# Image block: attention, Fourier magnitude-phase adaptive filtering, gated convolutions, output projection

A Trainium2 kernel in raw Bass, and a series of changes to it. Each change is traced through the code, then its result is given.

For each image five engine streams run a pipelined attention stage, a Fourier transform to magnitude and phase, a depthwise step, a per-pixel 3x3 filter stage, an inverse transform and a convolution stage. Most intermediates share one SBUF buffer, `AR`, in which later arrays reuse the bytes of earlier ones. In the filter stage, `c_sync` first moves `AC` into the row groups of `LOC` in two halves, counted by `s_local_moved[0]` and `s_local_moved[1]`. `filter_loop`, ahead of which `d_act` and `d_dve` await the first half, runs 56 steps per image for 52 values of `n`, eight unrolled, 44 in a `Fori` and four in a tail: `d_act` and `d_dve` build `LOCP` from `LOC`, `d_pe` makes logits, `d_pool` writes products into `PD`, and `d_dve` writes the filtered result into `FMP`. Only semaphores order the engines and the DMA moves against one another.

## The inputs

The reference program's inputs, by name, type and shape:

~~~text
x: float32 [32, 64, 128, 128]
L0_conv_W_Q: float32 [8, 64, 8]
L0_conv_W_K: float32 [8, 64, 8]
L0_conv_W_V: float32 [8, 64, 8]
L0_conv_W_O: float32 [64, 64]
L0_conv_ffn1_w: float32 [64, 64]
L0_conv_ffn1_b: float32 [64]
L0_conv_ffn2_w: float32 [64, 64]
L0_conv_ffn2_b: float32 [64]
L0_conv_g1: float32 [64]
L0_conv_b1: float32 [64]
L0_conv_g2: float32 [64]
L0_conv_b2: float32 [64]
L1_conv_norm1_g: float32 [64]
L1_conv_norm1_b: float32 [64]
L1_conv_fgn_l1_w: float32 [32, 128]
L1_conv_fgn_dw_w: float32 [32, 1, 3, 3]
L1_conv_fgn_gc_w: float32 [32, 32]
L1_conv_fgn_gc_b: float32 [32]
L1_conv_fgn_head_w: float32 [1152, 32]
L1_conv_fgn_head_b: float32 [1152]
L1_conv_norm2_g: float32 [64]
L1_conv_norm2_b: float32 [64]
L1_conv_ffn1_w: float32 [128, 64]
L1_conv_ffn_dw_w: float32 [128, 1, 3, 3]
L1_conv_se1_w: float32 [32, 128]
L1_conv_se1_b: float32 [32]
L1_conv_se2_w: float32 [128, 32]
L1_conv_se2_b: float32 [128]
L1_conv_ffn2_w: float32 [64, 128]
L1_conv_ffn2_b: float32 [64]
~~~

## The kernel

This version passes the check below. Parts that the changes do not touch are left out, as marked.

~~~python
from contextlib import ExitStack
import concourse.bass as bass
from concourse import mybir
F32 = mybir.dt.float32
F32R = mybir.dt.float32r
ALU = mybir.AluOpType
ACT = mybir.ActivationFunctionType
X = mybir.AxisListType.X
P = 128
C = 64
H = W = 128
KX = W // 2 + 1
KG = 33
NH, HD = 8, 8
RPC = 4
CH = RPC * W
NCH = (H // 2) // RPC
NY = 32
FG = 32
NQ = 4
QY = H // NQ
KR = 5
NK = KX // KR
FN = KR * QY
T9 = 9
PI = 3.1415925025939941
HALF_PI = 1.5707963267948966
TINY = 1e-30
SET_LN_EXP = 6
SET_SIGMOID = 2
HEAD_W1H2, HEAD_B1, HEAD_B2, HEAD_W1H1, HEAD_W2H1 = 0, FG, FG + 1, 2 * FG, 3 * FG
HEAD_GROUPS = (HEAD_W1H2, HEAD_W1H1, HEAD_W2H1)
VECS = ["g1", "b1", "f1b", "f2b", "g2", "b2", "n1g", "n1b", "n2g", "n2b", "ob", "gcb", "se2b",
        "se1b", "gate_mul", "gate_add", "minus_b2", "eps", "half_pi", "three", "tiny_mag", "pi", "se2b3", "f2c"]
NLOADED = VECS.index("eps")
def build(nc, x, vec, tabs, wqkv, wo, f1t, f2, l1t, dwt, gct, head, head_b, w1t, d9, se1t, se2t, w2t, ones, out):
    n_img = x.shape[0]
    ctx = ExitStack()
    with ctx:
        def sb(name, n, parts=P, dtype=F32):
            return ctx.enter_context(nc.sbuf_tensor(name, [parts, n], dtype))
        def sem(name):
            return ctx.enter_context(nc.semaphore(name))
        TB = sb("tables", 3 * P + 130 + 3 * 256 + P)
        o = [0]
        def tab(n):
            o[0] += n
            return TB[:, o[0] - n:o[0]]
        IDN, CEN, ONE = tab(P), tab(P), tab(P)
        DFTW = tab(130)
        DRE, DIM = tab(256), tab(256)
        ICS = tab(256)
        IFW = tab(P)
        V = sb("vectors", len(VECS))
        WQ = sb("w_qkv", 3 * 2 * C)
        WO = sb("w_o", P)
        W1 = sb("w_ffn1", P)
        W2 = sb("w_ffn2", P)
        LW = sb("w_local", NQ * P)
        DW = sb("w_dw", T9)
        GC = sb("w_gate", P)
        HW = sb("w_head", T9 * P)
        NEGI = sb("neg_identity", P, dtype=F32R)
        CW1 = sb("w_conv1", T9 * P, dtype=F32R)
        CW2 = sb("w_conv2", T9 * P, dtype=F32R)
        PR = sb("parts", T9 * P + 2 * FN + 4 * FN, dtype=F32R)
        SE1 = sb("w_se1", FG)
        SE2 = sb("w_se2", P, FG)
        WF = sb("w_out", 2 * P)
        SM = sb("small", 64)
        XC = sb("x_chan", NCH * CH)
        AR = sb("arena", 35844)
        PS = ctx.enter_context(nc.psum_tensor("ps", [P, 8, 512], F32))
        def vec_of(name, parts=P):
            i = VECS.index(name)
            return V[0:parts, i:i + 1]
        def area(off, n):
            return AR[:, off:off + n]
        XP1 = area(0, 8192)
        o[0] = 8192
        def part(n):
            o[0] += n
            return area(o[0] - n, n)
        PROD = part(RPC * 2 * 512)
        PV = [part(RPC * 2 * 512) for _ in range(2)]
        QS = [part(RPC * 384) for _ in range(2)]
        XN = [part(CH) for _ in range(4)]
        SC, EX, PB, OS, Y0, Y1 = (part(CH) for _ in range(6))
        SQ = [part(CH) for _ in range(3)]
        RS = [part(CH) for _ in range(3)]
        XH = [part(CH) for _ in range(3)]
        XT = part(CH)
        MX, SU, RI = part(C), part(C), part(C)
        AF = area(8192, 2 * KG * P)
        RE, IM, MG, TT = (area(16640 + i * KG * H, KG * H) for i in range(4))
        MPW = H + 2
        MP = area(0, (KX + 2) * MPW)
        LPW = QY + 2
        LP = area(8710, (KX + 2) * LPW)
        AC, UU = area(31200, KX * QY), area(13068, KX * QY)
        LOC = area(16640, NQ * KX * QY)
        HWG = PR[:, 0:T9 * P]
        MXF = [PR[:, T9 * P + i * FN:T9 * P + (i + 1) * FN] for i in range(2)]
        LOCP = [PR[:, T9 * P + (2 + i) * FN:T9 * P + (3 + i) * FN] for i in range(4)]
        FMP = area(24960, KX * H)
        PD = [area(8710 + i * T9 * FN, T9 * FN) for i in range(4)]
        EE = [area(14470, T9 * FN), area(33280, T9 * FN)]
        DEN = [area(15910 + i * FN, FN) for i in range(2)]
        RDN = [area(34720 + i * FN, FN) for i in range(4)]
        LSUM, GMUL = SM[:, 40:45], SM[:, 45:46]
        FM2, FP2 = area(0, KG * H), area(4224, KG * H)
        SN, CO = area(8448, KG * H), area(12672, KG * H)
        ZA, ZB = area(16896, C * P), area(25088, C * P)
        BF = area(0, C * P)
        XPW = W + 2
        XP = area(0, (H + 2) * XPW)
        HID = area(16900, H * W)
        o[0] = 33284
        SQE = part(CH)
        RSE = SQE
        XNE = [part(CH) for _ in range(2)]
        XW = [PR[:, i * 6 * XPW:(i + 1) * 6 * XPW] for i in range(2)]
        UE = [part(CH) for _ in range(2)]
        OB = [area(i * CH, CH) for i in range(2)]
        WS = area(2 * CH, 2 * P)
        SUMH = SM[:, 8:8 + NY]
        D9 = area(0, T9 * P)
        W9 = area(T9 * P, T9 * P)
        W1D = area(2 * T9 * P, P)
        WN = area((2 * T9 + 1) * P, P)
        s_x_loaded = sem("s_x_loaded")
# ... lines 132 to 179 left out
        s_phase_den = sem("s_phase_den")
        s_mag_done = sem("s_mag_done")
        s_half_tan = sem("s_half_tan")
        s_half_angle = sem("s_half_angle")
# ... lines 184 to 186 left out
        s_borders_zeroed = sem("s_borders_zeroed")
        s_phase_done = sem("s_phase_done")
        s_spectrum_padded = sem("s_spectrum_padded")
        s_local_copied = sem("s_local_copied")
# ... lines 191 to 254 left out
        s_written = [sem(f"s_written{i}") for i in range(2)]
        s_local_moved = [sem(f"s_local_moved{i}") for i in range(2)]
        def bank(b, n=512, off=0):
            return PS[:, b, off:off + n]
        lay3 = lambda a, n: a.rearrange("p (a b) -> p a b", b=n)
        def later(n, least=1):
            return not isinstance(n, int) or n >= least
        SUM_FIRST, SUM_THEN = (0, 1), (2, 3)
        QKV_BANK = (2, 3, 0, 2)
        def a_pe(pe, im, k, u, live):
            qk, _, at, ff, nm, tr = live
            if qk:
                if isinstance(k, int) and k == 0:
                    pe.wait_ge(s_x_loaded, (im + 1) * (NCH * 16))
                if later(k):
# ... lines 270 to 274 left out
            if qk:
                pe.wait_ge(s_square1, im * NCH + k + 1)
                if ff and (not isinstance(k, int) or k >= 4):
                    pe.wait_ge(s_ln2, im * NCH + k - 3)
                pe.matmul(bank(1), ONE, SQ[0], start=True, stop=True).then_inc(s_var1, 1)
# ... lines 280 to 299 left out
            def sum_values(rows):
                pvv = PV[u % 2].rearrange("p (m r c) -> p r m c", r=RPC, m=NH)
                for r in rows:
                    for m in range(NH // 2):
                        i = pe.matmul(bank(4, W, r * W), pvv[:, r, m], IDN, start=(r == 0 and m == 0),
                                      stop=(r == RPC - 1 and m == NH // 2 - 1), skip_group_check=True)
                return i
# ... lines 307 to 334 left out
            if at:
# ... lines 336 to 339 left out
                pe.matmul(bank(5), IDN, XN[(u - 2) % 4], start=False, stop=True).then_inc(s_attn_projected, 1)
        def rstd(act, im, k, src, dst, var, last_read, ln, done):
            act.wait_ge(var, im * NCH + k + 1)
            if later(k):
                act.wait_ge(last_read, im * NCH + k)
            act.activation(dst, src, ACT.Ln, bias=vec_of("eps")).then_inc(ln, 1)
            act.wait_ge(ln, im * NCH + k + 1)
            act.activation(dst, dst, ACT.Exp, scale=-0.5).then_inc(done, 1)
# ... lines 348 to 376 left out
            def take_qkv(rows):
                qsv = QS[u % 2].rearrange("p (j r c) -> p r j c", j=3, r=RPC)
                for r in rows:
                    act.wait_ge(s_qkv_made, im * (NCH * RPC) + RPC * k + r + 1)
                    act.activation(qsv[:, r], bank(QKV_BANK[r], 384).rearrange("p (j c) -> p j c", j=3),
                                   ACT.Copy).then_inc(s_qkv_copied, 1)
# ... lines 383 to 460 left out
        def a_pool(pool, im, k, u, live):
            if live[1]:
# ... lines 463 to 477 left out
                pool.tensor_tensor(tile_[:, 0:n], tile_[:, 0:n], tile_[:, n:2 * n], ALU.add).then_inc(s_pv_halved, 1)
        def pipeline(eng, stage, im):
            live = lambda k: tuple(0 <= k - j < NCH for j in range(6))
            for k in range(8):
                stage(eng, im, k, k % 4, live(k))
            with eng.Fori(2, NCH // 4) as k4:
                for u in range(4):
                    stage(eng, im, k4 * 4 + u, u, (True,) * 6)
            for k in range(NCH, NCH + 5):
                stage(eng, im, k, k % 4, live(k))
        B1 = [(i, min(3, C - i)) for i in range(0, C, 3)]
        B2 = [(i, min(4, KG - i)) for i in range(0, KG, 4)]
        NB1, NB2 = len(B1), len(B2)
        GP = 3
        NP = NB2 // GP
        PIECES = [(B2[GP * p][0], sum(n for _, n in B2[GP * p:GP * p + GP])) for p in range(NP)]
        af = AF.rearrange("p (r k m) -> p r k m", r=2, k=KG)
        afc = AF.rearrange("p (r k g c) -> p r k g c", r=2, k=KG, g=2)
        def piece(a, p):
            return a[:, PIECES[p][0] * H:(PIECES[p][0] + PIECES[p][1]) * H]
        def b_pe(pe, im):
            pe.wait_ge(s_pixels_copied, (im + 1) * NCH)
            xp = XP1.rearrange("p (h c) -> p h c", c=C)
            for g, (c0, n) in enumerate(B1):
                if g >= 4:
                    pe.wait_ge(s_dft_w_copied[g % 2], im * (NB1 // 2) + (g - 4) // 2 + 1)
# ... lines 504 to 508 left out
            pe.wait_ge(s_dft_w_copied[1], (im + 1) * (NB1 // 2))
            for g, (k0, n) in enumerate(B2):
                if g >= 4:
                    pe.wait_ge(s_dft_h_copied, im * NB2 + g - 3)
                for j in range(n):
                    a, b = af[:, 0, k0 + j], af[:, 1, k0 + j]
                    for ri in range(2):
                        dst = bank(2 * (g % 4) + ri, H, j * H)
# ... lines 517 to 520 left out
                i.then_inc(s_dft_h_made, 1)
        def b1_evac(eng, im, me, copy):
            for g, (c0, n) in enumerate(B1):
                if g % 2 == me:
                    eng.wait_ge(s_dft_w_made, im * NB1 + g + 1)
                    src = bank(g % 4, n * 130).rearrange("p (c r k) -> p r k c", c=n, r=2)
                    for h in range(2):
                        i = copy(afc[:, :, :, h, c0:c0 + n], src[:, :, 32 * h:32 * h + KG])
                    i.then_inc(s_dft_w_copied[me], 1)
        def b_act(act, im):
            b1_evac(act, im, 0, lambda o_, i_: act.activation(o_, i_, ACT.Copy))
            def root(p):
                act.wait_ge(s_mag_squared, im * NP + p + 1)
                act.activation(piece(MG, p), piece(MG, p), ACT.Sqrt)
                act.activation(piece(TT, p), piece(IM, p), ACT.Abs).then_inc(s_mag_and_abs, 1)
            for g, (k0, n) in enumerate(B2):
                act.wait_ge(s_dft_h_made, im * NB2 + g + 1)
                act.activation(RE[:, k0 * H:(k0 + n) * H], bank(2 * (g % 4), n * H), ACT.Copy)
                act.activation(IM[:, k0 * H:(k0 + n) * H], bank(2 * (g % 4) + 1, n * H), ACT.Copy).then_inc(s_dft_h_copied, 1)
                if g % GP == GP - 1:
                    p = g // GP
                    act.wait_ge(s_dft_h_copied, im * NB2 + g + 1)
                    act.activation(piece(MG, p), piece(RE, p), ACT.Square)
                    act.activation(piece(TT, p), piece(IM, p), ACT.Square).then_inc(s_re_im_squares, 1)
                    if p >= 1:
                        root(p - 1)
            root(NP - 1)
            for p in range(NP):
                act.wait_ge(s_phase_den, im * NP + p + 1)
                act.activation(piece(MG, p), piece(MG, p), ACT.Identity, bias=vec_of("tiny_mag")).then_inc(s_mag_done, 1)
                act.wait_ge(s_half_tan, im * NP + p + 1)
                act.activation(piece(RE, p), piece(RE, p), ACT.Arctan).then_inc(s_half_angle, 1)
                act.wait_ge(s_half_angle, im * NP + p + 1)
                act.activation(piece(RE, p), piece(RE, p), ACT.Identity, bias=vec_of("pi"), scale=-4.0).then_inc(s_angle_twice, 1)
        def b_dve(dve, im):
            b1_evac(dve, im, 1, lambda o_, i_: dve.tensor_copy(o_, i_))
            for p in range(NP):
                dve.wait_ge(s_mag_and_abs, im * NP + p + 1)
                dve.scalar_tensor_tensor(out=piece(TT, p), in0=piece(TT, p), scalar=TINY, in1=piece(MG, p),
                                         op0=ALU.add, op1=ALU.add).then_inc(s_phase_den, 1)
                dve.wait_ge(s_phase_den, im * NP + p + 1)
                dve.reciprocal(piece(TT, p), piece(TT, p)).then_inc(s_phase_den_inv, 1)
                dve.tensor_scalar(piece(IM, p), piece(IM, p), 0.0, 0.5, ALU.is_ge, ALU.subtract).then_inc(s_im_sign, 1)
                dve.wait_ge(s_phase_den_inv, im * NP + p + 1)
                dve.scalar_tensor_tensor(out=piece(RE, p), in0=piece(RE, p), scalar=TINY, in1=piece(TT, p),
                                         op0=ALU.add, op1=ALU.mult).then_inc(s_half_tan, 1)
                if p == 0:
                    dve.wait_ge(s_dft_h_made, (im + 1) * NB2)
                    dve.memset(mp[:, 0:KX + 2:KX + 1, :], 0.0).then_inc(s_borders_zeroed, 1)
                    dve.memset(mp[:, 1:KX + 1, 0:MPW:MPW - 1], 0.0).then_inc(s_borders_zeroed, 1)
                    dve.memset(lp[:, 0:KX + 2:KX + 1, :], 0.0).then_inc(s_borders_zeroed, 1)
        def b_pool(pool, im):
            for p in range(NP):
                pool.wait_ge(s_re_im_squares, im * NP + p + 1)
                pool.tensor_tensor(piece(MG, p), piece(MG, p), piece(TT, p), ALU.add).then_inc(s_mag_squared, 1)
            for p in range(NP):
                pool.wait_ge(s_angle_twice, im * NP + p + 1)
                pool.wait_ge(s_im_sign, im * NP + p + 1)
                pool.tensor_tensor(piece(RE, p), piece(RE, p), piece(IM, p), ALU.mult).then_inc(s_phase_done, 1)
        mp = MP.rearrange("p (k y) -> p k y", y=MPW)
        lp = LP.rearrange("p (k y) -> p k y", y=LPW)
        xpv = XP.rearrange("p (r c) -> p r c", c=XPW)
        def b_sync(sp, im):
            sp.wait_ge(s_dft_h_made, (im + 1) * NB2)
            for p, (k0, n) in enumerate(PIECES):
                for lo, src, ready in ((0, MG, s_mag_done), (C, RE, s_phase_done)):
                    sp.wait_ge(ready, im * NP + p + 1)
                    v = lay3(src, H)
                    k1 = max(k0, 1)
                    sp.dma_start(mp[lo:lo + C, 1 + k0:1 + k0 + n, 1:1 + H], v[0:C, k0:k0 + n]).then_inc(s_spectrum_padded, 16)
                    sp.dma_start(mp[lo:lo + C, 33 + k1:33 + k0 + n, 1:1 + H], v[C:P, k1:k0 + n]).then_inc(s_spectrum_padded, 16)
        C1R = 13
        NC1 = KX // C1R
        def c_pe(pe, im):
            pe.wait_ge(s_spectrum_padded, (im + 1) * (64 * NP))
            pe.wait_ge(s_borders_zeroed, (im + 1) * 3)
            for g in range(NC1):
                if g >= 2:
                    pe.wait_ge(s_local_copied, im * NC1 + g - 1)
                for q in range(NQ):
                    i = pe.matmul(bank(g % 2, C1R * LPW), LW[:, q * P:(q + 1) * P],
                                  mp[:, 1 + g * C1R:1 + (g + 1) * C1R, q * QY:q * QY + LPW],
                                  start=(q == 0), stop=(q == NQ - 1))
                i.then_inc(s_local_made, 1)
            pe.wait_ge(s_local_sum, im + 1)
            pe.matmul(bank(2, 1), GC[:, :], SM[:, 0:1], start=True, stop=True).then_inc(s_gate_logit, 1)
        CUT = [0] + [C1R * (g + 1) - 1 for g in range(NC1 - 1)] + [KX]
        FIRST = 3
        def cut(a, g):
            return a[:, CUT[g] * QY:CUT[g + 1] * QY]
        def c_act(act, im):
            load_set(act, SET_SIGMOID)
            for g in range(NC1 + 1):
                if g < NC1:
                    act.wait_ge(s_local_made, im * NC1 + g + 1)
                    act.activation(lp[:, 1 + g * C1R:1 + (g + 1) * C1R], lay3(bank(g % 2, C1R * LPW), LPW),
                                   ACT.Copy).then_inc(s_local_copied, 1)
                if g >= 1:
                    act.wait_ge(s_dw_taps, (im * NC1 + g) * T9)
                    act.activation(cut(UU, g - 1), cut(AC, g - 1), ACT.Relu, bias=vec_of("three")).then_inc(s_local_relu3, 1)
            act.wait_ge(s_gate_logit, im + 1)
            act.activation(SM[:, 1:2], bank(2, 1), ACT.Sigmoid, bias=vec_of("gcb"),
                           scale=1.0 / (6 * KX * H)).then_inc(s_gate, 1)
            act.wait_ge(s_gate_factor, im + 1)
            act.activation(HWG, HW[:, :], ACT.Copy, scale=GMUL).then_inc(s_head_part1, 1)
        def c_dve(dve, im):
            dve.wait_ge(s_borders_zeroed, (im + 1) * 3)
            a3 = lay3(AC, QY)
            def swish(g):
                dve.wait_ge(s_local_relu3, im * NC1 + g + 1)
                dve.scalar_tensor_tensor(out=cut(AC, g), in0=cut(UU, g), scalar=6.0, in1=cut(AC, g), op0=ALU.min,
                                         op1=ALU.mult, accum_out=LSUM[:, g:g + 1]).then_inc(s_local_swish, 1)
            for g in range(NC1):
                dve.wait_ge(s_local_copied, im * NC1 + g + 1)
                k0, k1 = CUT[g], CUT[g + 1]
                for t in range(T9):
                    src = lp[:, k0 + t % 3:k1 + t % 3, t // 3:t // 3 + QY]
                    w = DW[:, t:t + 1]
                    if t == 0:
                        dve.tensor_scalar(a3[:, k0:k1], src, w, None, ALU.mult).then_inc(s_dw_taps, 1)
                    else:
                        dve.wait_ge(s_dw_taps, (im * NC1 + g) * T9 + t)
                        dve.scalar_tensor_tensor(out=a3[:, k0:k1], in0=src, scalar=w, in1=a3[:, k0:k1], op0=ALU.mult,
                                                 op1=ALU.add).then_inc(s_dw_taps, 1)
                if g >= 1:
# ... lines 646 to 656 left out
        MOVES = (3 * NQ * 16 + 16, 3 * NQ * 16)
        def c_sync(sp, im):
            loc = LOC.rearrange("p (q k) -> p q k", q=NQ)
            for half, (g0, g1) in enumerate(((0, FIRST), (FIRST, NC1))):
                sp.wait_ge(s_local_swish, im * NC1 + g1)
                cols = slice(CUT[g0] * QY, CUT[g1] * QY)
                for q in range(NQ):
                    for row in HEAD_GROUPS:
                        sp.dma_start(loc[row:row + FG, q, cols],
                                     AC[q * FG:(q + 1) * FG, cols]).then_inc(s_local_moved[half], 16)
                if half == 0:
                    sp.dma_start(LOC[HEAD_B1:HEAD_B2 + 1, :], ones).then_inc(s_local_moved[0], 16)
        NF = NQ * NK
        def at(n_g, n_q, lag, full):
            if not full and not 0 <= n_g * NQ + n_q - lag < NF:
                return None
            g, q = n_g + (n_q - lag) // NQ, (n_q - lag) % NQ
            return g, q, g * NQ + q
        def logits(q):
            return PS[:, 3 * (q % 2):3 * (q % 2) + 3, 0:3 * FN].rearrange("p b (t n) -> p b t n", t=3)
        def head_in(g, q):
            return LOC.rearrange("p (q k) -> p q k", q=NQ)[:, q, bass.ds(g * FN, FN)]
        def d_pe(pe, im, g0, q0, full):
            if now := at(g0, q0, 1, full):
# ... lines 681 to 686 left out
                    i = pe.matmul(bank(b + t // 3, FN, (t % 3) * FN), HWG[:, t * P:(t + 1) * P], LOCP[q],
                                  start=(t % 3 == 0), stop=(t % 3 == 2), skip_group_check=True)
                i.then_inc(s_filt_logits, 1)
            if old := at(g0, q0, 4, full):
                _, qo, m = old
                pe.wait_ge(s_filt_products, im * NF + m + 1)
                if later(m, 2):
                    pe.wait_ge(s_filtered, im * NF + m - 1)
                for t in range(T9):
                    i = pe.matmul(bank(6 + qo % 2, FN), IDN, PD[qo][:, t * FN:(t + 1) * FN],
                                  start=(t == 0), stop=(t == T9 - 1))
                i.then_inc(s_filt_weighted, 1)
            if now:
                pe.wait_ge(s_filt_max, im * NF + n + 1)
                mx = MXF[q % 2].unsqueeze(1).broadcast_to([P, 3, FN])
                for j in range(3):
                    i = pe.matmul(bank(b + j, 3 * FN), NEGI[:, :], mx, start=False, stop=True,
                                  skip_group_check=True)
                i.then_inc(s_filt_shifted, 1)
        def d_dve(dve, im, g0, q0, full):
            if now := at(g0, q0, 1, full):
                _, q, n = now
                dve.wait_ge(s_filt_logits, im * NF + n + 1)
                if later(n, 2):
                    dve.wait_ge(s_filt_shifted, im * NF + n - 1)
                dve.tensor_reduce(MXF[q % 2], logits(q).rearrange("p b t n -> p n b t"),
                                  mybir.AxisListType.XY, ALU.max).then_inc(s_filt_max, 1)
            if nxt := at(g0, q0, 0, full):
                g, q, n = nxt
                r = slice(HEAD_W1H2, HEAD_W1H2 + FG)
                if isinstance(n, int) and n == 2 * NQ - 1:
                    dve.wait_ge(s_local_moved[1], (im + 1) * MOVES[1])
                dve.wait_ge(s_head_in_part1, im * NF + n + 1)
                dve.tensor_tensor(LOCP[q][r], head_in(g, q)[r], LOCP[q][r], ALU.subtract).then_inc(s_head_in_made, 1)
            if last := at(g0, q0, 2, full):
                _, q, n = last
                dve.wait_ge(s_filt_exp, im * NF + n + 1)
                if later(n, 2):
                    dve.wait_ge(s_filt_sum_inv, im * NF + n - 1)
                dve.tensor_reduce(DEN[q % 2], EE[q % 2].rearrange("p (t n) -> p n t", t=T9), X, ALU.add).then_inc(s_filt_sum, 1)
            if old := at(g0, q0, 4, full):
                g, q, n = old
                dve.wait_ge(s_filt_weighted, im * NF + n + 1)
                dve.wait_ge(s_filt_sum_inv, im * NF + n + 1)
                dst = lay3(FMP, H)[:, bass.ds(g * KR, KR), q * QY:(q + 1) * QY]
                dve.tensor_tensor(dst, lay3(bank(6 + q % 2, FN), QY), lay3(RDN[q], QY), ALU.mult).then_inc(s_filtered, 1)
        def d_act(act, im, g0, q0, full):
            if nxt := at(g0, q0, 0, full):
                g, q, n = nxt
                if isinstance(n, int) and n == 2 * NQ - 1:
                    act.wait_ge(s_local_moved[1], (im + 1) * MOVES[1])
                if later(n, 4):
                    act.wait_ge(s_filt_logits, im * NF + n - 3)
                act.activation(LOCP[q], head_in(g, q), ACT.Copy).then_inc(s_head_in_part1, 1)
            if now := at(g0, q0, 1, full):
                _, q, n = now
                act.wait_ge(s_filt_shifted, im * NF + n + 1)
                if later(n, 2):
                    act.wait_ge(s_filt_products, im * NF + n - 1)
                    act.wait_ge(s_filt_sum, im * NF + n - 1)
                act.activation(EE[q % 2].rearrange("p (b t n) -> p b t n", b=3, t=3), logits(q),
                               ACT.Exp).then_inc(s_filt_exp, 1)
            if last := at(g0, q0, 2, full):
                _, q, n = last
                act.wait_ge(s_filt_sum, im * NF + n + 1)
                if later(n, 4):
                    act.wait_ge(s_filtered, im * NF + n - 3)
                act.activation(RDN[q], DEN[q % 2], ACT.Ln).then_inc(s_filt_ln, 1)
                act.wait_ge(s_filt_ln, im * NF + n + 1)
                act.activation(RDN[q], RDN[q], ACT.Exp, scale=-1.0).then_inc(s_filt_sum_inv, 1)
        def d_pool(pool, im, g0, q0, full):
            if now := at(g0, q0, 1, full):
                g, q, n = now
                pool.wait_ge(s_filt_exp, im * NF + n + 1)
                if later(n, 4):
                    pool.wait_ge(s_filt_weighted, im * NF + n - 3)
                for i in range(3):
                    e = EE[q % 2].rearrange("p (i j k y) -> p i j k y", i=3, j=3, k=KR)[:, i]
                    d = PD[q].rearrange("p (i j k y) -> p i j k y", i=3, j=3, k=KR)[:, i]
                    win = mp[:, bass.ds(g * KR, KR), q * QY + i:q * QY + i + QY]
                    win = bass.AP(win.tensor, win.offset, [list(win.ap[0]), [MPW, 3]] + [list(a) for a in win.ap[1:]])
                    ins = pool.tensor_tensor(d, e, win, ALU.mult)
                ins.then_inc(s_filt_products, 1)
        def filter_loop(eng, stage, im):
            for g in range(2):
                for q in range(NQ):
                    stage(eng, im, g, q, False)
            with eng.Fori(2, NK) as g:
                for q in range(NQ):
                    stage(eng, im, g, q, True)
            for q in range(4):
                stage(eng, im, NK, q, False)
        TG = [(0, 1)] + [(k, min(4, 32 - k)) for k in range(1, 32, 4)] + [(32, 1)]
        NT = 2 * len(TG)
        za, zb = (a.rearrange("p (c k) -> p c k", k=P) for a in (ZA, ZB))
        bfc = BF.rearrange("p (h s c) -> p s h c", h=H // 2, s=2)
        def e_sync(sp, im):
            sp.wait_ge(s_filtered, (im + 1) * NF)
            f = lay3(FMP, H)
            for src, dst in ((f[0:C], FM2), (f[C:P], FP2)):
                for g in range(2):
                    sp.dma_start(lay3(dst, H)[g * C:(g + 1) * C], src[:, 32 * g:32 * g + KG]).then_inc(s_filtered_moved, 16)
        def e_pe(pe, im):
            n = 0
            for made, src in ((s_im_made, SN), (s_re_made, CO)):
                pe.wait_ge(made, im + 1)
                for k0, m in TG:
                    if n >= 4:
                        pe.wait_ge(s_spec_copied[0], im * NT + n - 3)
                        pe.wait_ge(s_spec_copied[1], im * NT + n - 3)
                    for j in range(m):
                        i = pe.transpose(bank(n % 4, P, j * P), src[:, (k0 + j) * H:(k0 + j + 1) * H], IDN)
                    i.then_inc(s_spec_transposed, 1)
                    n += 1
            pe.wait_ge(s_spec_copied[0], (im + 1) * NT)
            pe.wait_ge(s_spec_copied[1], (im + 1) * NT)
            for g in range(C // 4):
                if g >= 4:
# ... lines 805 to 814 left out
            for k in range(NCH):
# ... lines 816 to 821 left out
                i.then_inc(s_idft_w_made, 1)
        def e_zcopy(im, me, eng, n, real, k0, m, emit):
            src = bank(n % 4, m * P).rearrange("p (t g c) -> p g c t", t=m, g=2)
            first = (real and me == 0) or (not real and me == 1)
            off = k0 if first else 64 + k0
            todo = []
            for g in range(2):
                if not first and ((k0 == 0 and g == 0) or (k0 == 32 and g == 1)):
                    continue
                todo.append(((za, zb)[me][:, :, off + 32 * g:off + 32 * g + m], src[:, g]))
            for j, (dst, sr) in enumerate(todo):
                i = emit(dst, sr, real)
            i.then_inc(s_spec_copied[me], 1)
        def e_act(act, im):
# ... lines 836 to 841 left out
            for real in (False, True):
                for k0, m in TG:
                    act.wait_ge(s_spec_transposed, im * NT + n + 1)
                    if n % 2:
                        act.wait_ge(s_spec_copied[1], im * NT + n + 1)
                    e_zcopy(im, 0, act, n, real, k0, m, lambda o_, i_, r_: act.activation(o_, i_, ACT.Copy))
                    n += 1
            for g in range(0, C // 4, 2):
# ... lines 850 to 852 left out
        def e_dve(dve, im):
# ... lines 854 to 858 left out
            for real in (False, True):
                for k0, m in TG:
                    dve.wait_ge(s_spec_transposed, im * NT + n + 1)
                    if n % 2 == 0:
                        dve.wait_ge(s_spec_copied[0], im * NT + n + 1)
                    e_zcopy(im, 1, dve, n, real, k0, m,
                            lambda o_, i_, r_: dve.tensor_copy(o_, i_) if r_ else
                            dve.tensor_scalar(o_, i_, -1.0, None, ALU.mult))
# ... lines 867 to 876 left out
        def e_pool(pool, im):
            pool.wait_ge(s_sin_made, im + 1)
            pool.wait_ge(s_filtered_moved, (im + 1) * 64)
            pool.tensor_tensor(SN, SN, FM2, ALU.mult).then_inc(s_im_made, 1)
        def convs(k):
            if isinstance(k, int):
                first = [(max(2 * k - 7, 0), k - 3)] if 3 <= k <= NCH + 3 else []
                second = [(2 * k - 6, k + 13)] if 4 <= k <= NCH + 2 else []
                return first, second
            return [(k * 2 - 7, k - 3)], [(k * 2 - 6, k + 13)]
        def first_bank(m, u):
            return 0 if isinstance(m, int) and m == 0 else (2 * u - 7) % 4
        def f_pe(pe, im):
            def conv(m, mu, y):
                if later(m, 4):
                    pe.wait_ge(s_hidden_done, im * NY + m - 3)
                pe.wait_ge(s_rows_made, im * NY + m + 1)
                for t in range(T9):
                    src = lay3(XW[mu % 2], XPW)[:, t // 3:t // 3 + 4, t % 3:t % 3 + W]
                    for w in (CW2, CW1):
                        i = pe.matmul(bank(2 + mu % 4), w[:, t * P:(t + 1) * P], src,
                                      start=(t == 0 and w is CW2), stop=(t == T9 - 1 and w is CW1))
                i.then_inc(s_conv_made, 1)
            def step(k, u, rnd):
                norm = not isinstance(k, int) or k < NCH
                first, second = convs(k)
                if norm:
# ... lines 904 to 926 left out
            def project(k, u):
                for h in range(2):
                    i = pe.matmul(bank(u), WS[:, h * P:(h + 1) * P], HID[:, bass.ds(k * CH + h * (H * W // 2), CH)],
                                  start=(h == 0), stop=(h == 1))
                i.then_inc(s_projected, 1)
# ... lines 932 to 938 left out
            def relu3(m, mu):
                act.wait_ge(s_conv_made, im * NY + m + 1)
                if later(m, 2):
                    act.wait_ge(s_hidden_done, im * NY + m - 1)
                act.activation(UE[mu % 2], bank(2 + mu % 4), ACT.Relu, bias=vec_of("three")).then_inc(s_conv_relu3, 1)
            def part1(m, mu, y):
                if later(m, 2):
                    act.wait_ge(s_conv_made, im * NY + m - 1)
                act.activation(lay3(XW[mu % 2], XPW), xpv[:, bass.ds(y * 4, 6), :], ACT.Copy).then_inc(s_rows_part1, 1)
            def moved(k, u, rnd):
                r = rnd - 1 if u < 1 else rnd
                act.wait_ge(s_rows_moved[(u - 1) % 4], (im * (NCH // 4) + r + 1) * 64)
# ... lines 951 to 990 left out
            def swish(m, mu, y):
                dve.wait_ge(s_conv_relu3, im * NY + m + 1)
                dve.scalar_tensor_tensor(out=HID[:, bass.ds(y * CH, CH)], in0=UE[mu % 2], scalar=6.0,
                                         in1=bank(2 + mu % 4), op0=ALU.min, op1=ALU.mult,
                                         accum_out=SM[:, bass.ds(m + 8, 1)]).then_inc(s_hidden_done, 1)
            def part2(m, mu, y):
                hi = slice(C, P)
                dve.wait_ge(s_rows_part1, im * NY + m + 1)
                rows = lay3(XW[mu % 2], XPW)[hi]
                dve.tensor_tensor(rows, xpv[hi, bass.ds(y * 4, 6), :], rows, ALU.subtract).then_inc(s_rows_made, 1)
# ... lines 1001 to 1032 left out
            def add_out(k, u, j=0):
                dve.wait_ge(s_projected, im * NCH + k + 1)
                if not isinstance(k, int):
                    dve.wait_ge(s_written[u], (im * (NCH // 2) + j) * 32)
                dve.scalar_tensor_tensor(out=OB[u], in0=bank(u), scalar=vec_of("ob"),
                                         in1=XC[:, bass.ds(k * CH, CH)], op0=ALU.add, op1=ALU.add).then_inc(s_out_ready, 1)
# ... lines 1039 to 1054 left out
            def store(k, u):
                sp.wait_ge(s_out_ready, im * NCH + k + 1)
                for h in range(2):
                    sp.dma_start(xo[bass.ds(im, 1), h, :, bass.ds(k * CH, CH)].squeeze(0),
                                 OB[u][h * C:(h + 1) * C]).then_inc(s_written[u], 16)
# ... lines 1060 to 1071 left out
        def x_load(sp, im, j):
            for h in range(2):
                sp.dma_start(XC[h * C:(h + 1) * C, bass.ds(j * 2 * CH, 2 * CH)],
                             xi[bass.ds(im, 1), h, :, bass.ds(j * 2 * CH, 2 * CH)].squeeze(0)).then_inc(s_x_loaded, 16)
        def load_set(act, n):
            tables[0] += 1
            act.add_instruction(mybir.InstLoadActFuncSet(
                name=f"I-{900000 + tables[0]}", act_func_set_id=n, engine=mybir.EngineType.Activation,
                ins=[], outs=[]))
# ... lines 1081 to 1105 left out
        N_W = len(list(weight_loads())) * 16
        block = ctx.enter_context(nc.Block())
        @block.sync
        def _(sp):
            sp.wait_ge(s_weights_zeroed, 8)
            for dst, src in weight_loads():
                sp.dma_start(dst, src).then_inc(s_weights_loaded, 16)
            sp.wait_ge(s_weights_made, 9)
            with sp.Fori(0, NCH // 2) as j:
                x_load(sp, 0, j)
            def image(im, more):
                b_sync(sp, im)
                c_sync(sp, im)
                e_sync(sp, im)
                f_sync(sp, im, more)
# ... lines 1121 to 1127 left out
        def _(pool):
            for t in (WQ, WO, W1, LW, WF, HW, GC):
                pool.memset(t[:, :], 0.0).then_inc(s_weights_zeroed, 1)
            pool.memset(WN, 0.0).then_inc(s_weights_zeroed, 1)
            for i, v in enumerate((1e-5, HALF_PI, 3.0, 1e-8, 2 * HALF_PI)):
                pool.memset(V[:, NLOADED + i:NLOADED + i + 1], v).then_inc(s_vec_constants, 1)
            with pool.Fori(0, n_img) as im:
                pipeline(pool, a_pool, im)
                b_pool(pool, im)
                filter_loop(pool, d_pool, im)
                e_pool(pool, im)
# ... lines 1139 to 1153 left out
        def _(act):
# ... lines 1155 to 1157 left out
            with act.Fori(0, n_img) as im:
# ... lines 1159 to 1162 left out
                load_set(act, SET_LN_EXP)
                act.wait_ge(s_local_moved[0], (im + 1) * MOVES[0])
                filter_loop(act, d_act, im)
                e_act(act, im)
# ... lines 1167 to 1169 left out
        def _(dve):
# ... lines 1171 to 1188 left out
            with dve.Fori(0, n_img) as im:
                pipeline(dve, a_dve, im)
                b_dve(dve, im)
                c_dve(dve, im)
                dve.wait_ge(s_local_moved[0], (im + 1) * MOVES[0])
                filter_loop(dve, d_dve, im)
                e_dve(dve, im)
# ... lines 1196 to 1201 left out
    def trig(a, b, f):
        m = np.outer(a, b) % P
        t = f(2 * np.pi * np.arange(P) / P)
        t[np.abs(t) < 1e-12] = 0
        return t[m]
# ... lines 1207 to 1212 left out
def kernel(**inputs):
# ... lines 1214 to 1219 left out
    twice = lambda v: np.tile(v, 2)
    def head_rows(v):
        rows = np.zeros(P, v.dtype)
        for row in HEAD_GROUPS:
            rows[row:row + FG] = v
        return rows
# ... lines 1226 to 1229 left out
    vec = np.stack([twice(l0("g1")), twice(l0("b1")), twice(l0("ffn1_b")), twice(l0("ffn2_b")), twice(l0("g2")),
                    twice(l0("b2")), twice(l1("norm1_g")), twice(l1("norm1_b")), twice(l1("norm2_g")),
                    twice(l1("norm2_b")), twice(l1("ffn2_b")), head_rows(l1("fgn_gc_b")), l1("se2_b"),
                    np.tile(l1("se1_b"), NQ), head_rows(np.full(FG, 1 / 6, np.float32)), bias_rows, minus_b2], 1)
# ... lines 1234 to 1255 left out
    args = [nc.dram_tensor(k, v.shape, mybir.dt.from_np(v.dtype), kind="ExternalInput").ap() for k, v in arrays.items()]
    out = nc.dram_tensor("out_dram", a["x"].shape, F32, kind="ExternalOutput").ap()
# ... lines 1258 to 1261 left out
~~~

## The check

Each version is built for the chip and then run in the instruction-level simulator with its race detector on. The run must end, and the outputs must be finite and agree with the reference within bounds. A version can fail by a data race (a PSUM bank conflict among them), a semaphore race, a deadlock, NaN or inf, wrong values, a read of memory that it has not written, or a refusal by the build. The simulator fills memory that was never written with NaN and refuses most reads of bytes that still belong to an earlier tile.

## Change 1, to the kernel above

~~~diff
--- before.py
+++ after.py
@@ -733,8 +733,6 @@
         def d_act(act, im, g0, q0, full):
             if nxt := at(g0, q0, 0, full):
                 g, q, n = nxt
-                if isinstance(n, int) and n == 2 * NQ - 1:
-                    act.wait_ge(s_local_moved[1], (im + 1) * MOVES[1])
                 if later(n, 4):
                     act.wait_ge(s_filt_logits, im * NF + n - 3)
                 act.activation(LOCP[q], head_in(g, q), ACT.Copy).then_inc(s_head_in_part1, 1)
@@ -771,6 +769,8 @@
             for g in range(2):
                 for q in range(NQ):
                     stage(eng, im, g, q, False)
+            if stage in (d_act, d_dve):
+                eng.wait_ge(s_local_moved[1], (im + 1) * MOVES[1])
             with eng.Fori(2, NK) as g:
                 for q in range(NQ):
                     stage(eng, im, g, q, True)
~~~

The wait for `s_local_moved[1]` leaves `d_act`'s step `n == 2 * NQ - 1`, and `filter_loop` gains one before its `Fori` for `d_act` and `d_dve`. Two things are to be checked: whether every `head_in` slice that `d_act` reads before that `Fori` is covered by `s_local_moved[0]`, and whether `c_sync`'s second-half reads of `AC` end before `d_dve` writes `FMP` there.

Before its `Fori`, `filter_loop` runs eight steps, in which `d_act` reads `head_in` for `g` = 0 and 1. With `FN` = 160 these are columns 0 to 319 of each block of `LOC`. `CUT[FIRST]` is 38, so the first half of `c_sync` moves columns 0 to 1215. `act.wait_ge(s_local_moved[0], (im + 1) * MOVES[0])` stands ahead of the loop and asks for 208 counts per image, all 13 moves. Column 1216 is first read at `g` = 7, inside the `Fori` and behind the new wait.

`FMP` starts at 24960, and the second half of `AC` at 31200 + 1216 = 32416, which is row 58, column 32 of `FMP`. `d_dve` first reaches it at `g` = 11. DVE has by then passed its wait at `n == 2 * NQ - 1` and the one before the `Fori`. Both ask for 192, which is 12 moves of 16, so every read of `AC` has ended. `c_sync` itself awaits only `s_local_swish`, which `c_dve` raises before DVE enters the loop.

Verdict: it passes the check.

Result: the version passed the check.

## Change 2, to the kernel above

~~~diff
--- before.py
+++ after.py
@@ -582,8 +582,8 @@
         xpv = XP.rearrange("p (r c) -> p r c", c=XPW)
         def b_sync(sp, im):
             sp.wait_ge(s_dft_h_made, (im + 1) * NB2)
-            for p, (k0, n) in enumerate(PIECES):
-                for lo, src, ready in ((0, MG, s_mag_done), (C, RE, s_phase_done)):
+            for lo, src, ready in ((0, MG, s_mag_done), (C, RE, s_phase_done)):
+                for p, (k0, n) in enumerate(PIECES):
                     sp.wait_ge(ready, im * NP + p + 1)
                     v = lay3(src, H)
                     k1 = max(k0, 1)
~~~

`b_sync` now issues the moves of all `MG` pieces into `mp` before those of any `RE` piece. Two things are to be checked: whether every `s_mag_done` and `s_phase_done` increment that `b_sync` awaits can arrive without a move issued later, and whether `s_spectrum_padded` reaches `c_pe`'s `64 * NP` per image only once all pieces of `mp` have landed.

`s_mag_done` is raised by `b_act` after `s_phase_den`, which `b_dve` raises after `s_mag_and_abs`. `s_phase_done` is raised by `b_pool` after `s_angle_twice` from `b_act` and `s_im_sign` from `b_dve`. The waits behind these are `s_phase_den_inv`, `s_half_tan`, `s_half_angle`, `s_mag_squared`, `s_re_im_squares` and the transform counters, all raised by compute engines. `s_spectrum_padded`, the only counter the moves raise, is awaited in `c_pe`, a later stage. Every awaited piece can therefore be finished while `b_sync` holds all its moves back.

`B2` has 9 groups, so `NP` is 3. Two sources, 3 pieces and 2 moves of 16 each give 192, exactly `64 * NP`, in either loop order. Reaching (im + 1) * 192 needs all 12 moves of the image in full. The moves write disjoint places: `MG` to partitions 0 to 63 and `RE` to 64 to 127, with rows 1 to 33 and 34 to 65. Each keeps its own wait for its piece, so none reads early, and `c_pe` starts on a complete `mp`.

Verdict: it passes the check.

Result: the version passed the check.

## Change 3, on top of change 1

~~~diff
--- before.py
+++ after.py
@@ -714,8 +714,6 @@
             if nxt := at(g0, q0, 0, full):
                 g, q, n = nxt
                 r = slice(HEAD_W1H2, HEAD_W1H2 + FG)
-                if isinstance(n, int) and n == 2 * NQ - 1:
-                    dve.wait_ge(s_local_moved[1], (im + 1) * MOVES[1])
                 dve.wait_ge(s_head_in_part1, im * NF + n + 1)
                 dve.tensor_tensor(LOCP[q][r], head_in(g, q)[r], LOCP[q][r], ALU.subtract).then_inc(s_head_in_made, 1)
             if last := at(g0, q0, 2, full):
@@ -733,6 +731,8 @@
         def d_act(act, im, g0, q0, full):
             if nxt := at(g0, q0, 0, full):
                 g, q, n = nxt
+                if isinstance(n, int) and n == 2 * NQ - 1:
+                    act.wait_ge(s_local_moved[1], (im + 1) * MOVES[1])
                 if later(n, 4):
                     act.wait_ge(s_filt_logits, im * NF + n - 3)
                 act.activation(LOCP[q], head_in(g, q), ACT.Copy).then_inc(s_head_in_part1, 1)
~~~

`d_dve` loses its wait for `s_local_moved[1]` at `n == 2 * NQ - 1`, `d_act` regains one there, and both waits in `filter_loop` stay. Two things are to be checked: whether `d_dve` reads no second-half column of `LOC` and writes no `FMP` byte over `AC` before `s_local_moved[1]` is complete, and whether the moves `d_act` awaits can finish without its later steps.

In the eight steps before the `Fori`, `d_dve` reads `head_in` for n = 0 to 7, columns 0 to 319 of a block. `c_sync` moves columns 0 to 1215 in its first half, and DVE waits for `s_local_moved[0]` ahead of `filter_loop`. With a lag of 4, the same steps write `FMP` for n = 0 to 3, rows 0 to 4, up to 25599, while `AC` starts at 31200. Next comes `eng.wait_ge(s_local_moved[1], (im + 1) * MOVES[1])` for `d_dve`. Second-half columns are read from `g` = 7 and the second half of `AC` is overwritten from `g` = 11, both after that wait.

The second half of `c_sync` waits for `s_local_swish` at im * 5 + 5 and then issues 12 moves, 192 counts. `swish` belongs to `c_dve`, and the DVE block runs `c_dve(dve, im)` before `filter_loop(dve, d_dve, im)`. `c_sync` awaits no counter of the filter stage, so the moves finish without any step of `d_act` after n = 7. The second wait of `d_act`, in `filter_loop`, asks for the same count again.

Verdict: it passes the check.

Result: the version passed the check.

## Change 4, on top of change 3

~~~diff
--- before.py
+++ after.py
@@ -97,7 +97,7 @@
         MP = area(0, (KX + 2) * MPW)
         LPW = QY + 2
         LP = area(8710, (KX + 2) * LPW)
-        AC, UU = area(31200, KX * QY), area(13068, KX * QY)
+        AC, UU = area(10988, KX * QY), area(13068, KX * QY)
         LOC = area(16640, NQ * KX * QY)
         HWG = PR[:, 0:T9 * P]
         MXF = [PR[:, T9 * P + i * FN:T9 * P + (i + 1) * FN] for i in range(2)]
@@ -731,8 +731,6 @@
         def d_act(act, im, g0, q0, full):
             if nxt := at(g0, q0, 0, full):
                 g, q, n = nxt
-                if isinstance(n, int) and n == 2 * NQ - 1:
-                    act.wait_ge(s_local_moved[1], (im + 1) * MOVES[1])
                 if later(n, 4):
                     act.wait_ge(s_filt_logits, im * NF + n - 3)
                 act.activation(LOCP[q], head_in(g, q), ACT.Copy).then_inc(s_head_in_part1, 1)
~~~

`AC` moves from offset 31200 to 10988, and `d_act` loses its wait at `n == 2 * NQ - 1`, leaving those in `filter_loop`. Two things are to be checked: whether the `head_in` slices read before the `Fori` are covered by `s_local_moved[0]`, and whether `d_pool` writes no byte of `AC` through `PD` while `c_sync`'s second-half moves may still read it.

Before the `Fori`, `d_act` and `d_dve` read `head_in` for `g` = 0 and 1, columns 0 to 319. The first half of `c_sync` moves columns 0 to 1215, and both engines wait for `s_local_moved[0]` ahead of `filter_loop`. These reads are covered.

`AC` now spans 10988 to 13067, and its second half, from column 1216, is 12204 to 13067. `PD[1]` is 10150 to 11589 and touches only the first half. `PD[2]` is 11590 to 13029, written in thirds of 480. The first third ends at 12069, still in the first half. The second third is 12070 to 12549 and covers second-half bytes.

`d_pool` writes it at n = 2, in step 3, after waiting for `s_filt_exp` at im * 52 + 3. `d_act` and `d_dve` wait for `s_local_moved[1]` only after step 7, so that count carries no order on it. SP may still be reading `AC[0:32, 1216:2080]` for the three row groups of q = 0, and those moves then copy products into `LOC`. This is a data race.

Verdict: it fails with a data race.

Result: the version failed with a data race.

~~~text
RaceCondition: Single-core race (core 0)
WRITE(arena) without proper synchronization with prior op READ(arena) that updates s_local_moved1 to 48, but this WRITE only waited on s_local_moved1 >= 0. The prior op is SDMA packets on HWDGE queue of SP (qSPDynamicHW) engines 0,1,2,3,4,5,6,7,8,9,10,11,12,13,14,15 (#85 on engine 0).
Prior Instruction I-182 :  SP DMACopy out=[dt.float32@arena_set+3458880:[[35844, 32], [1, 864]]] in=[dt.float32@arena_set+12204:[[35844, 32], [1, 864]]] queue=qSPDynamicHW mode=Copy oob_is_err=True cce_op=AluOpType.bypass single_packet=False ant_dge_precooked=False  update:S[s_local_moved1]+=16
[cut]
~~~

## Change 5, to the kernel above

~~~diff
--- before.py
+++ after.py
@@ -714,8 +714,6 @@
             if nxt := at(g0, q0, 0, full):
                 g, q, n = nxt
                 r = slice(HEAD_W1H2, HEAD_W1H2 + FG)
-                if isinstance(n, int) and n == 2 * NQ - 1:
-                    dve.wait_ge(s_local_moved[1], (im + 1) * MOVES[1])
                 dve.wait_ge(s_head_in_part1, im * NF + n + 1)
                 dve.tensor_tensor(LOCP[q][r], head_in(g, q)[r], LOCP[q][r], ALU.subtract).then_inc(s_head_in_made, 1)
             if last := at(g0, q0, 2, full):
~~~

`d_dve` loses its wait for `s_local_moved[1]`; `d_act` keeps its own at `n == 2 * NQ - 1`. Two things are to be checked: whether `s_head_in_part1` orders each `d_dve` read of second-half `LOC` columns after the moves that `d_act` awaited, and whether `d_dve`'s `FMP` writes over `AC` come after `c_sync`'s second-half reads of `AC` have ended.

`d_act` at n = 7 waits for `s_local_moved[1]` at 192 per image and then issues the activation that raises `s_head_in_part1` for the eighth time. Only seven of the image's increments stand ahead of that wait, so any count of 8 or more proves that it was passed. Column 1216 of a `LOC` block is first read at `g` = 7, n = 28, since `g` = 6 ends at column 1119. There `d_dve` first runs `dve.wait_ge(s_head_in_part1, im * NF + n + 1)`, a count of 29. Its read follows all 12 second-half moves.

`FMP` at 24960 meets the second half of `AC`, 32416 to 33279, from row 58, column 32. Rows 55 to 59 belong to `g` = 11, so the first such write is n = 44, row 59, in step 48. In that step the read part of `d_dve` comes before the write and waits for `s_head_in_part1` at 49. That is past 8, so the moves have landed and no longer read `AC` when `FMP` is written there.

Verdict: it passes the check.

Result: the version passed the check.

## Change 6, on top of change 5

~~~diff
--- before.py
+++ after.py
@@ -714,6 +714,8 @@
             if nxt := at(g0, q0, 0, full):
                 g, q, n = nxt
                 r = slice(HEAD_W1H2, HEAD_W1H2 + FG)
+                if isinstance(n, int) and n == 2 * NQ - 1:
+                    dve.wait_ge(s_local_moved[1], (im + 1) * MOVES[1])
                 dve.wait_ge(s_head_in_part1, im * NF + n + 1)
                 dve.tensor_tensor(LOCP[q][r], head_in(g, q)[r], LOCP[q][r], ALU.subtract).then_inc(s_head_in_made, 1)
             if last := at(g0, q0, 2, full):
@@ -731,8 +733,6 @@
         def d_act(act, im, g0, q0, full):
             if nxt := at(g0, q0, 0, full):
                 g, q, n = nxt
-                if isinstance(n, int) and n == 2 * NQ - 1:
-                    act.wait_ge(s_local_moved[1], (im + 1) * MOVES[1])
                 if later(n, 4):
                     act.wait_ge(s_filt_logits, im * NF + n - 3)
                 act.activation(LOCP[q], head_in(g, q), ACT.Copy).then_inc(s_head_in_part1, 1)
~~~

The wait for `s_local_moved[1]` at `n == 2 * NQ - 1` returns to `d_dve` and is removed from `d_act`. Two things are to be checked: whether `d_act`'s first read of a second-half `LOC` column through `head_in` is ordered after `d_dve`'s wait by way of `s_filt_logits`, and whether `d_dve`'s `FMP` writes over `AC` follow `c_sync`'s second-half reads.

`d_act` first reads column 1216 at n = 28, because `g` = 7 covers columns 1120 to 1279. Before it stands `act.wait_ge(s_filt_logits, im * NF + n - 3)`, a count of 25, raised by the logits of n = 24 in step 25. In step 24 the PE stream holds `pe.wait_ge(s_filt_max, im * NF + n + 1)` with n = 23, ahead of those matmuls, and the Trainium skill's page "TensorE: Matmul & The Clock Gate" states that matmuls start and complete in program order. The 24th `s_filt_max` comes from step 24 of `d_dve`, behind its wait for `s_local_moved[1]` in step 7. The read thus follows 192 counts, all 12 second-half moves.

The `FMP` writes are on DVE itself. Rows from 58, column 32 lie over 32416 and beyond, the second half of `AC`, and are first written for n = 44 in step 48. The wait in step 7 is earlier in the same stream and its full count means that each move has ended its read. `c_sync` awaits only `s_local_swish` from `c_dve`, so that wait is met.

Verdict: it passes the check.

Result: the version passed the check.

## Change 7, on top of change 5

~~~diff
--- before.py
+++ after.py
@@ -731,8 +731,6 @@
         def d_act(act, im, g0, q0, full):
             if nxt := at(g0, q0, 0, full):
                 g, q, n = nxt
-                if isinstance(n, int) and n == 2 * NQ - 1:
-                    act.wait_ge(s_local_moved[1], (im + 1) * MOVES[1])
                 if later(n, 4):
                     act.wait_ge(s_filt_logits, im * NF + n - 3)
                 act.activation(LOCP[q], head_in(g, q), ACT.Copy).then_inc(s_head_in_part1, 1)
~~~

`d_act` loses its wait for `s_local_moved[1]` at `n == 2 * NQ - 1`, where `d_dve` already has none. Two things are to be checked: whether the `head_in` reads of second-half `LOC` columns are still ordered after the moves counted by `s_local_moved[1]`, and whether `d_dve`'s `FMP` writes over `AC` are still ordered after `c_sync`'s second-half reads of `AC`.

`head_in` at `g` = 7 covers columns 1120 to 1279 of a block, while the first half of `c_sync` ends at column 1215. Columns 1216 to 1279 come from the second half, whose first move writes `loc[0:32, 0, 1216:2080]` and raises `s_local_moved[1]` by 16. `d_act` reads them for q = 0 at n = 28, in the `Fori`. Its waits there are `s_filt_logits` at im * 52 + 25 and, ahead of the loop, `s_local_moved[0]`. Counter 25 follows from steps up to n = 24, whose columns end at 1119. `d_act`, `d_dve` and `filter_loop` hold no wait for `s_local_moved[1]`, so step 28 may copy `LOC` into `LOCP[0]` before the move has landed.

`d_dve` writes `FMP` over the second half of `AC`, from 32416, first at n = 44 in step 48. Its `s_head_in_part1` count passes on no order for those moves either, a second fault. The read in step 28 is met first, and `d_dve`'s own read of n = 28 waits for that activation. The result is a data race on `LOC`.

Verdict: it fails with a data race.

Result: the version failed with a data race.

~~~text
RaceCondition: Single-core race (core 0)
READ(arena) without proper synchronization with prior op WRITE(arena) that updates s_local_moved1 to 16, but this READ only waited on s_local_moved1 >= 0. The prior op is SDMA packets on HWDGE queue of SP (qSPDynamicHW) engines 0,1,2,3,4,5,6,7,8,9,10,11,12,13,14,15 (#83 on engine 0).
Prior Instruction I-180 :  SP DMACopy wait:S[s_local_swish]>=R[SP_tmp_177] out=[dt.float32@arena_set+17856:[[35844, 32], [1, 864]]] in=[dt.float32@arena_set+32416:[[35844, 32], [1, 864]]] queue=qSPDynamicHW mode=Copy oob_is_err=True cce_op=AluOpType.bypass single_packet=False ant_dge_precooked=False  update:S[s_local_moved1]+=16
[cut]
~~~
